# A change to a kernel

A Trainium2 kernel in raw Bass. Each change is traced through the code before it is run; then its result is given, and at the end why.

## The inputs

The reference program's inputs, by name, type and shape:

~~~text
x: float32 [8, 1024, 512]
ctx_512: float32 [8, 64, 256]
g_xattn: float32 [1]
g_ffn: float32 [1]
L0_xattn_Wq: float32 [512, 512]
L0_xattn_bq: float32 [512]
L0_xattn_Wk: float32 [256, 512]
L0_xattn_bk: float32 [512]
L0_xattn_Wv: float32 [256, 512]
L0_xattn_bv: float32 [512]
L0_xattn_Wo: float32 [512, 512]
L0_xattn_bo: float32 [512]
L0_ffn_ternary_weight: int32 [512, 512]
L0_ffn_bias: float32 [512]
L0_ffn_act_scale: float32 []
~~~

## The kernel

This version passes the check below. Parts that the changes do not touch are left out, as marked.

~~~python
from contextlib import ExitStack
import concourse.bass as bass
from concourse import mybir
P = 128
D = 512
HEADS = 16
DK = D // HEADS
B, L, KEYS, DI = 8, 1024, 64, 256
GT = 512
T = GT // P
G = B * L // GT
GPB = L // GT
C = D // P
HPC = P // DK
PAIRS = HEADS // 2
CI = DI // P
VW = 2 * DK + 2
WSCALE = 16.0
PSCALE_LN = 6 * 0.6931471805599453
SM_SCALE = float(DK) ** -0.5 / WSCALE
EPS = 1e-5
QB = 127.0
# ... lines 23 to 28 stand in the diff
I32 = mybir.dt.int32
ALU = mybir.AluOpType
# ... lines 31 to 33 left out
G0, G1 = G - 2, G - 1
B1 = G1 // GPB
def has(g):
    return not isinstance(g, int) or 0 <= g < G
def build(nc, x, ctx_in, g_x, g_f, wq, bq, wk, bk, wv, bv, wo, bo, wt, bias, act_scale, out):
    x_g = x.rearrange("b (g p t) d -> (b g) p t d", g=GPB, p=P)
    out_g = out.rearrange("b (g p t) d -> (b g) p t d", g=GPB, p=P)
    with ExitStack() as ctx:
        def sb(name, shape, dt):
            return ctx.enter_context(nc.sbuf_tensor(name, shape, dt))
        def sem(name):
            return ctx.enter_context(nc.semaphore(name))
        ps_score = ctx.enter_context(nc.psum_tensor("ps_score", [P, 2, 1024], F32))
        ps_proj = ctx.enter_context(nc.psum_tensor("ps_proj", [P, 2, 512], F32))
        ps_tr = ctx.enter_context(nc.psum_tensor("ps_tr", [P, 2, 512], F32))
        x_in = sb("x_in", [P, 2, T, D], F32)
        res = sb("res", [P, 2, T, D], F32)
        xn = sb("xn", [P, 2, D], F32)
        xn_hilo = sb("xn_hilo", [P, T, 2, D], F16)
# ... lines 53 to 60 left out
        pT_hi = sb("pT_hi", [P, PAIRS, GT], F16)
        pT_lo = sb("pT_lo", [P, PAIRS, GT], F16)
        rden = sb("rden", [P, T, HEADS], F32)
        att = sb("att", [P, T, D], F32)
        attT_hi = sb("attT_hi", [P, C, GT], F16)
        attT_lo = sb("attT_lo", [P, C, GT], F16)
        y = sb("y", [P, T, D], F32)
# ... lines 68 to 74 stand in the diff
        sum2 = sb("sum2", [P, T], F32)
        nmean2 = sb("nmean2", [P, T], F32)
        sq2 = sb("sq2", [P, T], F32)
        ve2 = sb("ve2", [P, T], F32)
        rstd2 = sb("rstd2", [P, T], F32)
        a2 = sb("a2", [P, T], F32)
        nb2 = sb("nb2", [P, T], F32)
# ... lines 82 to 85 left out
        wt_T = sb("wt_T", [P, C, D], BF16)
        kT_hi = sb("kT_hi", [P, C, B * KEYS], F16)
        kT_lo = sb("kT_lo", [P, C, B * KEYS], F16)
        v_all = sb("v_all", [P, B, D], F16)
# ... lines 90 to 96 stand in the diff
        bq_c = sb("bq_c", [P, C], F32)
        bk_c = sb("bk_c", [P, C], F32)
        bq16 = sb("bq16", [P, C], F32)
        bv_b = sb("bv_b", [P, D], F32)
# ... lines 101 to 104 left out
        consts = sb("consts", [P, 4], F32)
# ... lines 106 to 125 left out
        masks_zeroed, masks_ready, half_ready = sem("masks_zeroed"), sem("masks_ready"), sem("half_ready")
        zeroed, gates_ready, chain = sem("zeroed"), sem("gates_ready"), sem("chain")
        bq16_ready = sem("bq16_ready")
        wq_hi_ready, wq_ready, wo_hi_ready, wo_ready = (
            sem(n) for n in ("wq_hi_ready", "wq_ready", "wo_hi_ready", "wo_ready"))
# ... lines 131 to 136 stand in the diff
            sem(n) for n in ("kv_projected", "kv32_ready", "kv_hi_ready", "kv_split"))
        wtb_ready, wt_transposed, wt_ready = (sem(n) for n in ("wtb_ready", "wt_transposed", "wt_ready"))
        biases_ready = sem("biases_ready")
        st1_done, mv1_done, ve1_done, rstd1_done, ln1_done = (
            sem(n) for n in ("st1_done", "mv1_done", "ve1_done", "rstd1_done", "ln1_done"))
        xn_ready, xn_hi_ready, xn_split, xnT_ready = (
            sem(n) for n in ("xn_ready", "xn_hi_ready", "xn_split", "xnT_ready"))
        q_projected, qT_hi_ready, qT_ready = (sem(n) for n in ("q_projected", "qT_hi_ready", "qT_ready"))
        kb_ready, vb_ready = sem("kb_ready"), sem("vb_ready")
        max_scored, max_ready, max_transposed, maxT_ready = (
            sem(n) for n in ("max_scored", "max_ready", "max_transposed", "maxT_ready"))
        q_placed, max_spread, queries_seen = sem("q_placed"), sem("max_spread"), sem("queries_seen")
        scored, p32_ready, p_hi_ready, p_ready, p_last_ready = (
            sem(n) for n in ("scored", "p32_ready", "p_hi_ready", "p_ready", "p_last_ready"))
        pv_done, rden_ready, att_ready = sem("pv_done"), sem("rden_ready"), sem("att_ready")
        att_transposed, attT_hi_ready, attT_ready = (
            sem(n) for n in ("att_transposed", "attT_hi_ready", "attT_ready"))
        res_biased, wo_done, x1_ready = sem("res_biased"), sem("wo_done"), sem("x1_ready")
        nmean2_done, sq2_done, ve2_done, rstd2_done, a2_done, ln2_done = (
            sem(n) for n in ("nmean2_done", "sq2_done", "ve2_done", "rstd2_done", "a2_done", "ln2_done"))
        y_ready, yq_ready = sem("y_ready"), sem("yq_ready")
# ... lines 158 to 169 stand in the diff
                step(LOOP_START + 1 + 2 * it, it + 1, 0)
            for s in range(LOOP_END, LAST_STEP + 1):
                step(s, s // 2, s % 2)
        @block.sync
        def _(sp):
# ... lines 175 to 209 left out
            def place_queries(s, n):
                sp.wait_ge(qT_ready, C * (s + 1) + 2 * n + 2)
                if has(s):
                    sp.sem_inc(queries_seen, 1)
                    sp.wait_ge(scored, C * s + 2 * n + 2)
                for dst, row, src in ((q_hilo, 0, qT_hi), (q_hilo, 64, qT_lo), (q_max, 0, qT_hi)):
# ... lines 216 to 225 stand in the diff
                last_of_batch = slot == 1 and has(s) and has(s + 1)
                if has(s + 3):
# ... lines 228 to 234 left out
                for n in range(2):
                    if has(s - 1):
# ... lines 237 to 242 stand in the diff
                if last_of_batch:
                    sp.wait_ge(pv_done, T * (s + 1))
                    place_values(b + 1)
# ... lines 246 to 251 stand in the diff
                    sp.dma_start(v_all[row:row + KEYS, half_n:B:2, :],
                                 src[half_n * KEYS:(half_n + 1) * KEYS, :, :]).then_inc(v_moved, 16)
# ... lines 254 to 276 left out
        def _(pe):
# ... lines 278 to 281 left out
            def project_q(g, s, slot, c, ks=range(C)):
                if ks[0] > 0:
                    pass
                elif c >= 2:
                    pe.wait_ge(qT_ready, C * g + c - 1)
                elif has(s - 1):
                    pe.wait_ge(x1_ready, T * (s - 1) + c + 3)
                elif has(g - 1):
                    pe.wait_ge(qT_ready, C * (g - 1) + c + 3)
                if c == 0 and ks[0] == 0:
                    pe.wait_ge(xnT_ready, 32 * (g + 1))
                cs = slice(c * P, (c + 1) * P)
                for k in ks:
                    high, low = (xnT[:, slot, :, i, k, :] for i in range(2))
                    last = split_mm(ps_proj[:, c % 2, :],
                                    ((wq_hi[:, k, cs], high), (wq_hi[:, k, cs], low), (wq_lo[:, k, cs], high)),
                                    k == 0, k == C - 1)
                if ks[-1] == C - 1:
                    last.then_inc(q_projected, 1)
            def score_for_max(s, b, t):
# ... lines 302 to 311 stand in the diff
                last.then_inc(max_scored, 1)
            def transpose_max(s, half_n):
                if has(s - 1):
                    pe.wait_ge(attT_ready, T * (s - 1) + half_n + 3)
# ... lines 316 to 320 left out
            def score(s, c):
                if c >= 2:
                    pe.wait_ge(p_hi_ready, C * s + c - 1)
                else:
                    pe.wait_ge(max_ready, T * s + c + 3)
                pe.wait_ge(max_spread, C * s + c + 1)
                for j in range(2):
                    p = 2 * c + j
                    dst = ps_score[:, c % 2, j * GT:(j + 1) * GT]
                    pe.matmul(dst, kb_hi[:, p, :], q_hilo[:, p, :], start=True, stop=False)
                    last = pe.matmul(dst, kb_lo[:, p, :], q_max[:, p, :], start=False, stop=True)
# ... lines 332 to 338 stand in the diff
                    pe.wait_ge(p_ready, (C - 1) * (s + 1))
                    pe.wait_ge(p_last_ready, s + 1)
                    pe.wait_ge(vb_ready, 64 * (b + 1))
                ts = slice(t * P, (t + 1) * P)
                for p in range(PAIRS):
# ... lines 344 to 351 stand in the diff
                if t >= 2:
# ... lines 353 to 359 stand in the diff
            def project_out(g, s, t):
                if t >= 2:
                    pe.wait_ge(x1_ready, T * g + t - 1)
                pe.wait_ge(attT_ready, T * g + t + 1)
                ts = slice(t * P, (t + 1) * P)
                for k in range(C):
                    last = split_mm(ps_proj[:, t % 2, :],
# ... lines 367 to 381 left out
            def step(s, b, slot):
# ... lines 383 to 394 left out
                if has(s + 1):
                    project_q(s + 1, s, 1 - slot, 0, range(0, C // 2))
                if has(s):
                    transpose_max(s, 0)
# ... lines 399 to 411 stand in the diff
                    if has(s):
# ... lines 413 to 513 left out
        def _(act):
            def copy(dst, src, scale=1.0):
# ... lines 516 to 522 stand in the diff
                nc.scalar.activation(xn[:, t % 2, :], x_in[:, slot, t, :], ACT.Identity, scale=rstd1[:, slot, t:t + 1],
                                     bias=nb1[:, slot, t:t + 1]).then_inc(xn_ready, 1)
# ... lines 525 to 529 left out
            def high_qT(g, c):
                act.wait_ge(q_projected, C * g + c + 1)
                nc.scalar.activation(qT_hi[:, c, :], ps_proj[:, c % 2, :], ACT.Identity,
                                     bias=bq16[:, c:c + 1]).then_inc(qT_hi_ready, 1)
# ... lines 534 to 537 left out
            def probabilities(s, c):
                act.wait_ge(scored, C * s + c + 1)
                if c >= 2:
                    act.wait_ge(p_ready, (C - 1) * s + c - 1)
                elif has(s - 1):
                    if c == 0:
                        act.wait_ge(p_ready, (C - 1) * s)
                    else:
                        act.wait_ge(p_last_ready, s)
                nc.scalar.activation(p32[:, c % 2, :], ps_score[:, c % 2, :], ACT.Exp, scale=SM_SCALE,
                                     bias=PSCALE_LN).then_inc(p32_ready, 1)
                nc.scalar.activation(pT_hi[:, 2 * c:2 * c + 2, :].rearrange("p a n -> p (a n)"), ps_score[:, c % 2, :],
                                     ACT.Exp, scale=SM_SCALE, bias=PSCALE_LN).then_inc(p_hi_ready, 1)
            def deviation2(g, slot, t):
# ... lines 552 to 557 stand in the diff
                     ps_tr[:, t % 2, :].rearrange("p (c n) -> p c n", c=C)).then_inc(attT_hi_ready, 1)
            def step(s, b, slot):
# ... lines 560 to 568 left out
                for t in range(T):
# ... lines 570 to 572 left out
                    if t != T - 2 and has(s - 1):
                        deviation2(s - 1, 1 - slot, min(t + 1, T - 1))
# ... lines 575 to 593 stand in the diff
            act.wait_ge(wk_loaded, 16)
            copy(wk_hi, wk32, WSCALE).then_inc(wk_hi_ready, 1)
            act.wait_ge(ctx_transposed, 1)
            copy(ctxT_hi, ps_score[:, 0, :].rearrange("p (k n) -> p k n", k=CI)).then_inc(ctxT_hi_ready, 1)
# ... lines 598 to 641 left out
            probabilities(0, C - 1)
            high_attT(0, 0)
            high_attT(0, 1)
            run_steps(act, step)
# ... lines 646 to 666 stand in the diff
            links = [0]
            def link(ins):
# ... lines 669 to 686 stand in the diff
                V.bn_stats(st1[:, t, :], x_in[:, slot, t, :]).then_inc(st1_done, 1)
            def low_p_last(s):
                dve.wait_ge(p_hi_ready, C * (s + 1))
                V.tensor_tensor(pT_lo[:, PAIRS - 2:PAIRS, :].rearrange("p a n -> p (a n)"), p32[:, (C - 1) % 2, :],
                                pT_hi[:, PAIRS - 2:PAIRS, :].rearrange("p a n -> p (a n)"),
# ... lines 692 to 703 stand in the diff
                                       in1=qT_hi[:, c, :], op0=ALU.add, op1=ALU.subtract).then_inc(qT_ready, 1)
            def row_max(s, t):
                dve.wait_ge(max_scored, T * s + t + 1)
                V.tensor_reduce(nmax[:, t, :], ps_score[:, t % 2, :].rearrange("p (h k) -> p h k", k=KEYS),
                                AX_X, ALU.max, negate=True).then_inc(max_ready, 1)
            def add_attention(g, slot, t):
                dve.wait_ge(res_biased, T * g + t + 1)
                dve.wait_ge(wo_done, T * g + t + 1)
                V.scalar_tensor_tensor(out=res[:, slot, t, :], in0=ps_proj[:, t % 2, :], scalar=consts[:, 0:1],
                                       in1=res[:, slot, t, :], op0=ALU.mult, op1=ALU.add,
                                       accum_out=sum2[:, t:t + 1]).then_inc(x1_ready, 1)
# ... lines 715 to 744 stand in the diff
                V.scalar_tensor_tensor(out=res[:, slot, t, :], in0=ps_proj[:, t % 2, :], scalar=consts[:, 3:4],
# ... lines 746 to 821 stand in the diff
                if n >= 2:
                    dve.wait_ge(kv_split, n - 1)
                src = ps_score[:, 1, (n % 2) * 512:(n % 2 + 1) * 512]
# ... lines 825 to 839 left out
            stats1(1, 0, 0)
            stats1(1, 0, 1)
            shifted_kv(0)
# ... lines 843 to 867 stand in the diff
            shifted_kv(7)
# ... lines 869 to 891 stand in the diff
                row_max(0, t)
            low_qT(1, 1)
            for c in range(C):
                spread_max(0, c)
# ... lines 896 to 902 stand in the diff
            link(V.reciprocal(consts[:, 2:3], consts[:, 1:2]))
            link(V.tensor_tensor(consts[:, 3:4], gate[:, 1:2], consts[:, 1:2], ALU.mult))
            V.tensor_scalar(bo_b[:, :], bo_b[:, :], gate[:, 0:1], None, ALU.mult).then_inc(biases_ready, 1)
            V.tensor_scalar(bias_b[:, :], bias_b[:, :], gate[:, 1:2], None, ALU.mult).then_inc(biases_ready, 1)
# ... lines 907 to 918 left out
            def attention_of(g, slot, t):
                add_attention(g, slot, t)
                mean2(g, t)
# ... lines 922 to 925 left out
            attention_of(G0, 0, 0)
            row_max(G1, 2)
            row_max(G1, 3)
# ... lines 929 to 968 stand in the diff
        @block.gpsimd
        def _(pool):
            gp = nc.gpsimd
# ... lines 972 to 980 stand in the diff
                                 pT_hi[:, 2 * c:2 * c + 2, :].rearrange("p a n -> p (a n)"),
                                 ALU.subtract).then_inc(p_ready, 1)
            def bias_x(s, b, slot, t):
                if t == 0:
                    pool.wait_ge(res_loaded[slot], 16 * (b + 1))
                gp.tensor_tensor(res[:, slot, t, :], res[:, slot, t, :], bo_b[:, :], ALU.add).then_inc(res_biased, 1)
            def bias_x1(g, slot, t):
# ... lines 988 to 1010 stand in the diff
            gp.memset(kb_lo[:, :, :], 0.0).then_inc(masks_zeroed, 1)
# ... lines 1012 to 1015 left out
            selector = kb_lo[:, :, :].rearrange("p a (h k) -> p a h k", h=2)
            gp.affine_select(out=selector, in_=selector, compare_op=ALU.not_equal, fill=16.0, base=-64,
                             pattern=[[-2, PAIRS], [-1, 2], [0, KEYS]], channel_multiplier=1).then_inc(masks_ready, 1)
# ... lines 1019 to 1025 stand in the diff
            for n in range(C + B // 2):
                pool.wait_ge(kv_hi_ready, n + 1)
                dst, high = (kT_lo[:, n, :], kT_hi[:, n, :]) if n < C else (v2_lo[:, n - C, :], v2_hi[:, n - C, :])
# ... lines 1029 to 1037 stand in the diff
            pool.wait_ge(biases_ready, 2)
# ... lines 1039 to 1055 stand in the diff
          "L0_xattn_Wv", "L0_xattn_bv", "L0_xattn_Wo", "L0_xattn_bo", "L0_ffn_ternary_weight", "L0_ffn_bias",
          "L0_ffn_act_scale"]
# ... lines 1058 to 1075 left out
~~~

## The check

Each version is built for the chip and then run in the instruction-level simulator with its race detector on. The run must end, and the outputs must be finite and agree with the reference within bounds. A version can fail by a data race, a semaphore race, a deadlock, NaN or inf, wrong values, a read of memory that it has not written, or a refusal by the build. The simulator fills memory that was never written with NaN and refuses most reads of bytes that still belong to an earlier tile. The race detector takes semaphore waits and drains, with what follows from them, as order. Queue order serves between TensorE's matmuls and transposes, except in the row-tile case below; on another engine it does not order a compute instruction's write after an earlier compute instruction's read, whatever the distance. It also counts as data races, when nothing orders them, two engines on one PSUM bank and 32-partition quadrant, reads included; two matmuls from different row tiles of one tiling mode into one bank and quadrant; and two Pool instructions in which different Q7 cores both read or both write the same 16 partitions, the cores being counted from each operand's start partition. A wait on an engine's compute instruction covers its earlier compute instructions. Most reads of SBUF or PSUM bytes last written under another tensor's name are refused, padding included.

## Change 1, to the kernel above

~~~diff
--- before.py
+++ after.py
@@ -23,6 +23,7 @@
 MAGIC = 12582912.0
 FMAX = 3.0e38
 Q_MOVES = 16 * 12
+K_MOVES = 16 * 3 * HPC
 F32 = mybir.dt.float32
 F16 = mybir.dt.float16
 BF16 = mybir.dt.bfloat16
@@ -68,7 +69,7 @@
         yq = sb("yq", [P, T, D], BF16)
         yqT = sb("yqT", [P, T, C, P], BF16)
         st1 = sb("st1", [P, T, 6], F32)
-        mv1 = sb("mv1", [P, 4, T], F32)
+        mv1 = sb("mv1", [P, T, 2], F32)
         ve1 = sb("ve1", [P, T], F32)
         rstd1 = sb("rstd1", [P, 2, T], F32)
         nb1 = sb("nb1", [P, 2, T], F32)
@@ -90,7 +91,7 @@
         kb_hi = sb("kb_hi", [P, PAIRS, P], F16)
         kb_lo = sb("kb_lo", [P, PAIRS, P], F16)
         vb_hi = sb("vb_hi", [P, PAIRS, VW], F16)
-        vb_lo = sb("vb_lo", [P, PAIRS, 2 * DK], F16)
+        vb_lo = sb("vb_lo", [P, PAIRS, VW], F16)
         ident = sb("ident", [P, P], F32)
         identb = sb("identb", [P, P], BF16)
         half = sb("half", [P, T], F32)
@@ -131,6 +132,7 @@
         wk_hi_ready, wk_ready, wv_hi_ready, wv_ready = (
             sem(n) for n in ("wk_hi_ready", "wk_ready", "wv_hi_ready", "wv_ready"))
         v_moved, split_seen = sem("v_moved"), sem("split_seen")
+        stats_seen, rounded_seen = sem("stats_seen"), sem("rounded_seen")
         ctx_transposed, ctxT_hi_ready, ctxT_ready = (
             sem(n) for n in ("ctx_transposed", "ctxT_hi_ready", "ctxT_ready"))
         kv_projected, kv32_ready, kv_hi_ready, kv_split = (
@@ -158,12 +160,6 @@
         y_rounded, yqT_ready = sem("y_rounded"), [sem("yqT_ready0"), sem("yqT_ready1")]
         x1_biased, ffn_done, out_ready = sem("x1_biased"), sem("ffn_done"), sem("out_ready")
         block = ctx.enter_context(nc.Block())
-        def place_keys(b, copy):
-            for dst, row, src in ((kb_hi, 0, kT_hi), (kb_hi, 64, kT_hi), (kb_lo, 0, kT_lo)):
-                for j in range(HPC):
-                    row_j = row + j % 2 * DK
-                    copy(dst[row_j:row_j + DK, j // 2:PAIRS:2, j % 2 * KEYS:(j % 2 + 1) * KEYS],
-                         src[j * DK:(j + 1) * DK, :, bass.ts(b, KEYS)]).then_inc(kb_ready, 1)
         def run_steps(engine, step):
             with engine.Fori(0, (LOOP_END - LOOP_START) // 2) as it:
                 step(LOOP_START + 2 * it, it, 1)
@@ -216,10 +212,16 @@
                     for j in range(2):
                         sp.dma_start(dst[row:row + 64, 4 * n + j:4 * n + j + 3:2, :],
                                      src[64 * j:64 * j + 64, 2 * n:2 * n + 2, :]).then_inc(q_placed, 16)
+            def place_keys(b):
+                for dst, row, src in ((kb_hi, 0, kT_hi), (kb_hi, 64, kT_hi), (kb_lo, 0, kT_lo)):
+                    for j in range(HPC):
+                        row_j = row + j % 2 * DK
+                        sp.dma_start(dst[row_j:row_j + DK, j // 2:PAIRS:2, j % 2 * KEYS:(j % 2 + 1) * KEYS],
+                                     src[j * DK:(j + 1) * DK, :, bass.ts(b, KEYS)]).then_inc(kb_ready, 16)
             def place_values(b):
                 for dst, row in ((vb_hi, 0), (vb_lo, KEYS)):
                     for h in range(2):
-                        sp.dma_start(dst[h * KEYS:(h + 1) * KEYS, :, h * DK:(h + 1) * DK],
+                        sp.dma_start(dst[h * KEYS:(h + 1) * KEYS, :, h * (DK + 1):h * (DK + 1) + DK],
                                      v_all[row:row + KEYS, bass.ts(b, 1), :]
                                      .rearrange("p o (a e d) -> p (o a) e d", e=2, d=DK)[:, :, h, :]).then_inc(vb_ready, 16)
             def step(s, b, slot):
@@ -237,6 +239,9 @@
                         transpose_yq(s - 1, n)
                     if has(s + 1):
                         place_queries(s, n)
+                if last_of_batch:
+                    sp.wait_ge(scored, C * (s + 1))
+                    place_keys(b + 1)
                 if has(s - 1):
                     sp.wait_ge(out_ready, T * s)
                     sp.dma_start(out_g[s - 1], res[:, 1 - slot, :, :]).then_inc(out_stored[1 - slot], 16)
@@ -246,6 +251,8 @@
             transpose_xn(0, 0)
             sp.wait_ge(xn_ready, T)
             sp.dma_start(x_in[:, 0, :, :], x_g[2]).then_inc(x_loaded[0], 16)
+            sp.wait_ge(kv_split, C)
+            place_keys(0)
             sp.wait_ge(kv_split, C + B // 2)
             for half_n in range(2):
                 for row, src in ((0, v2_hi), (KEYS, v2_lo)):
@@ -302,10 +309,10 @@
                 if t >= 2:
                     pe.wait_ge(max_ready, T * s + t - 1)
                 elif has(s - 1):
-                    pe.wait_ge(att_ready, 2 * (T * (s - 1) + t + 3))
+                    pe.wait_ge(att_ready, T * (s - 1) + t + 3)
                 if t == 0:
                     pe.wait_ge(q_placed, Q_MOVES * (s + 1))
-                    pe.wait_ge(kb_ready, 3 * HPC * (b + 1))
+                    pe.wait_ge(kb_ready, K_MOVES * (b + 1))
                 for p in range(PAIRS):
                     last = pe.matmul(ps_score[:, t % 2, p * P:(p + 1) * P], q_hilo[:, p, t * P:(t + 1) * P],
                                      kb_hi[:, p, :], start=True, stop=True)
@@ -332,7 +339,7 @@
                 last.then_inc(scored, 1)
             def apply_v(s, b, t):
                 if t >= 2:
-                    pe.wait_ge(att_ready, 2 * (T * s + t - 1))
+                    pe.wait_ge(att_ready, T * s + t - 1)
                 else:
                     pe.wait_ge(p_hi_ready, C * s + t + 3)
                 if t == 0:
@@ -344,8 +351,7 @@
                     col = (p // 4) * 512 + (p % 4) * VW
                     dst = ps_score[:, t % 2, col:col + VW]
                     pe.matmul(dst, pT_hi[:, p, ts], vb_hi[:, p, :], start=True, stop=False)
-                    pe.matmul(dst[:, 0:2 * DK], pT_hi[:, p, ts], vb_lo[:, p, :], start=False, stop=False,
-                              skip_group_check=True)
+                    pe.matmul(dst, pT_hi[:, p, ts], vb_lo[:, p, :], start=False, stop=False)
                     last = pe.matmul(dst, pT_lo[:, p, ts], vb_hi[:, p, :], start=False, stop=True)
                 last.then_inc(pv_done, 1)
             def transpose_att(s, t):
@@ -353,7 +359,9 @@
                     pe.wait_ge(attT_ready, T * s + t - 1)
                 else:
                     pe.wait_ge(maxT_ready, 2 * s + t + 1)
-                pe.wait_ge(att_ready, 2 * (T * s + t + 1))
+                    if has(s - 1):
+                        pe.wait_ge(y_rounded, T * (s - 1) + t + 3)
+                pe.wait_ge(att_ready, T * s + t + 1)
                 for c in range(C):
                     last = pe.transpose(ps_tr[:, t % 2, c * P:(c + 1) * P], att[:, t, c * P:(c + 1) * P], ident[:, :])
                 last.then_inc(att_transposed, 1)
@@ -399,13 +407,11 @@
                     transpose_max(s, 1)
                 if has(s + 1):
                     project_q(s + 1, s, 1 - slot, 0, range(C // 2, C))
-                for c in range(C):
-                    if c in (1, 3) and has(s + 1):
-                        project_q(s + 1, s, 1 - slot, (c + 1) // 2)
-                    if has(s):
-                        score(s, c)
-                if has(s + 1):
-                    project_q(s + 1, s, 1 - slot, C - 1)
+                for n in range(2):
+                    score(s, 2 * n)
+                    score(s, 2 * n + 1)
+                    project_q(s + 1, s, 1 - slot, n + 1)
+                project_q(s + 1, s, 1 - slot, C - 1)
                 for t in range(T):
                     if has(s - 1):
                         feed_forward(s - 1, s, t)
@@ -516,7 +522,7 @@
                 return nc.scalar.activation(dst, src, ACT.Copy, scale=scale)
             def normalise(g, slot, t):
                 if t == 0:
-                    act.wait_ge(ln1_done, g + 1)
+                    act.wait_ge(ln1_done, T * (g + 1))
                 n = T * g + t - 1
                 if not isinstance(n, int) or n > 0:
                     act.wait_ge(xn_split, n)
@@ -552,6 +558,16 @@
                 act.wait_ge(nmean2_done, T * g + t + 1)
                 nc.scalar.activation(y[:, t, :], res[:, slot, t, :], ACT.Square, bias=nmean2[:, t:t + 1],
                                      accum_out=sq2[:, t:t + 1]).then_inc(sq2_done, 1)
+            def scaled_norm2(g, slot, t):
+                act.wait_ge(ln2_done, T * g + t + 1)
+                if t >= 2:
+                    act.wait_ge(y_rounded, T * g + t - 1)
+                elif has(g + 1):
+                    act.wait_ge(maxT_ready, 2 * (g + 1) + t + 1)
+                else:
+                    act.wait_ge(attT_ready, T * g + t + 3)
+                nc.scalar.activation(ps_tr[:, t % 2, :], res[:, slot, t, :], ACT.Identity, scale=a2[:, t:t + 1],
+                                     bias=nb2[:, t:t + 1]).then_inc(y_ready, 1)
             def high_attT(s, t):
                 act.wait_ge(att_transposed, T * s + t + 1)
                 copy(attT_hi[:, :, t * P:(t + 1) * P],
@@ -575,19 +591,20 @@
                 if has(s):
                     max_rows(s, 0)
                     max_rows(s, 1)
-                for c in range(C):
-                    if c in (0, 1, 3) and has(s + 1):
-                        high_qT(s + 1, (c + 1) // 2)
-                    if has(s):
-                        probabilities(s, c)
-                if has(s + 1):
-                    high_qT(s + 1, C - 1)
-                if slot == 1 and has(s) and has(s + 1):
-                    act.wait_ge(scored, C * (s + 1))
-                    place_keys(b + 1, copy)
-                if has(s):
-                    for t in range(2):
-                        high_attT(s, t)
+                scaled_norm2(s - 1, 1 - slot, 0)
+                scaled_norm2(s - 1, 1 - slot, 1)
+                high_qT(s + 1, 0)
+                probabilities(s, 0)
+                probabilities(s, 1)
+                high_qT(s + 1, 1)
+                scaled_norm2(s - 1, 1 - slot, 2)
+                probabilities(s, 2)
+                scaled_norm2(s - 1, 1 - slot, 3)
+                probabilities(s, 3)
+                high_qT(s + 1, 2)
+                high_qT(s + 1, 3)
+                for t in range(2):
+                    high_attT(s, t)
             def high_kv(n):
                 act.wait_ge(kv32_ready, n + 1)
                 copy(kT_hi[:, n, :] if n < C else v2_hi[:, n - C, :], kv32[:, n % 2, :]).then_inc(kv_hi_ready, 1)
@@ -646,21 +663,29 @@
             high_attT(G0, 2)
             high_attT(G0, 3)
             deviation2(G0, 0, 0)
+            deviation2(G0, 0, 1)
             max_rows(G1, 0)
             max_rows(G1, 1)
-            deviation2(G0, 0, 1)
+            scaled_norm2(G0, 0, 0)
+            scaled_norm2(G0, 0, 1)
             probabilities(G1, 0)
             deviation2(G0, 0, 2)
             probabilities(G1, 1)
             probabilities(G1, 2)
             deviation2(G0, 0, 3)
             probabilities(G1, 3)
-            high_attT(G1, 0)
-            high_attT(G1, 1)
-            high_attT(G1, 2)
-            high_attT(G1, 3)
-            for t in range(T):
-                deviation2(G1, 1, t)
+            scaled_norm2(G0, 0, 2)
+            scaled_norm2(G0, 0, 3)
+            for t in range(T):
+                high_attT(G1, t)
+            deviation2(G1, 1, 0)
+            deviation2(G1, 1, 1)
+            scaled_norm2(G1, 1, 0)
+            scaled_norm2(G1, 1, 1)
+            deviation2(G1, 1, 2)
+            deviation2(G1, 1, 3)
+            scaled_norm2(G1, 1, 2)
+            scaled_norm2(G1, 1, 3)
         @block.vector
         def _(dve):
             V = nc.vector
@@ -669,18 +694,13 @@
                 links[0] += 1
                 ins.then_inc(chain, 1)
                 dve.wait_ge(chain, links[0])
-            def variance(g, st, st_done, mv, mv_done, ve, ve_done):
-                dve.wait_ge(st_done, T * (g + 1))
-                V.tensor_tensor(mv[:, 1, :], st[:, :, 1], st[:, :, 4], ALU.subtract).then_inc(mv_done, 1)
-                V.scalar_tensor_tensor(out=mv[:, 2, :], in0=st[:, :, 2], scalar=EPS * D, in1=st[:, :, 5],
-                                       op0=ALU.add, op1=ALU.add).then_inc(mv_done, 1)
-                V.tensor_tensor(mv[:, 0, :], st[:, :, 1], st[:, :, 4], ALU.add).then_inc(mv_done, 1)
-                dve.wait_ge(mv_done, 4 * g + 1)
-                V.scalar_tensor_tensor(out=mv[:, 3, :], in0=mv[:, 1, :], scalar=0.25, in1=mv[:, 1, :],
-                                       op0=ALU.mult, op1=ALU.mult).then_inc(mv_done, 1)
-                dve.wait_ge(mv_done, 4 * (g + 1))
-                V.scalar_tensor_tensor(out=ve[:, :], in0=mv[:, 2, :], scalar=1.0 / D, in1=mv[:, 3, :],
-                                       op0=ALU.mult, op1=ALU.add).then_inc(ve_done, 1)
+            def variance(g):
+                dve.wait_ge(st1_done, T * (g + 1))
+                dve.sem_inc(stats_seen, 1)
+                for t in range(T):
+                    V.bn_aggr(mv1[:, t, :], st1[:, t, :]).then_inc(mv1_done, 1)
+                dve.wait_ge(mv1_done, T * (g + 1))
+                V.tensor_scalar(ve1[:, :], mv1[:, :, 1], EPS, None, ALU.add).then_inc(ve1_done, 1)
             def stats1(b1, slot, t):
                 if t == 0:
                     dve.wait_ge(x_loaded[slot], 16 * b1)
@@ -692,12 +712,9 @@
                                 ALU.subtract).then_inc(p_last_ready, 1)
             def shift1(g, slot):
                 dve.wait_ge(rstd1_done, g + 1)
-                V.scalar_tensor_tensor(out=nb1[:, slot, :], in0=mv1[:, 0, :], scalar=-0.5, in1=rstd1[:, slot, :],
-                                       op0=ALU.mult, op1=ALU.mult).then_inc(ln1_done, 1)
-            def low_xn(g, t):
-                dve.wait_ge(xn_hi_ready, T * g + t + 1)
-                V.tensor_tensor(xn_hilo[:, t, 1, :], xn[:, t % 2, :], xn_hilo[:, t, 0, :],
-                                ALU.subtract).then_inc(xn_split, 1)
+                for t in range(T):
+                    V.tensor_scalar(nb1[:, slot, t:t + 1], mv1[:, t, 0:1], rstd1[:, slot, t:t + 1], -1.0,
+                                    ALU.mult, ALU.mult).then_inc(ln1_done, 1)
             def low_qT(g, c):
                 dve.wait_ge(qT_hi_ready, C * g + c + 1)
                 V.scalar_tensor_tensor(out=qT_lo[:, c, :], in0=ps_proj[:, c % 2, :], scalar=bq16[:, c:c + 1],
@@ -715,30 +732,26 @@
             def mean2(g, t):
                 dve.wait_ge(x1_ready, T * g + t + 1)
                 V.tensor_scalar(nmean2[:, t:t + 1], sum2[:, t:t + 1], -1.0 / D, None, ALU.mult).then_inc(nmean2_done, 1)
-            def variance2(g, part=0, tiles=slice(0, T)):
-                dve.wait_ge(sq2_done, T * g + tiles.stop)
-                V.tensor_scalar(ve2[:, tiles], sq2[:, tiles], 1.0 / D, EPS, ALU.mult, ALU.add).then_inc(ve2_done, 1)
+            def variance2(g, n):
+                dve.wait_ge(sq2_done, T * g + 2 * n + 2)
+                V.tensor_scalar(ve2[:, 2 * n:2 * n + 2], sq2[:, 2 * n:2 * n + 2], 1.0 / D, EPS,
+                                ALU.mult, ALU.add).then_inc(ve2_done, 1)
             def spread_max(s, c):
                 dve.wait_ge(maxT_ready, 2 * (s + 1))
                 V.tensor_copy(q_max[64:64 + HEADS, 2 * c:2 * c + 2, :],
                               nmaxT[:, :].unsqueeze(1).broadcast_to([HEADS, 2, GT])).then_inc(max_spread, 1)
-            def shift2(g, part=0, tiles=slice(0, T)):
-                dve.wait_ge(rstd2_done, g + part + 1)
-                V.tensor_scalar(a2[:, tiles], rstd2[:, tiles], consts[:, 2:3], None, ALU.mult).then_inc(a2_done, 1)
-                dve.wait_ge(a2_done, g + part + 1)
-                V.tensor_tensor(nb2[:, tiles], nmean2[:, tiles], a2[:, tiles], ALU.mult).then_inc(ln2_done, 1)
-            def scaled_norm2(g, slot, t):
-                if t == 0:
-                    dve.wait_ge(ln2_done, g + 1)
-                V.tensor_scalar(y[:, t, :], res[:, slot, t, :], a2[:, t:t + 1], nb2[:, t:t + 1],
-                                ALU.mult, ALU.add).then_inc(y_ready, 1)
-            def quantise(g, n):
+            def shift2(g, n):
+                dve.wait_ge(rstd2_done, 2 * g + n + 1)
+                V.tensor_scalar(a2[:, 2 * n:2 * n + 2], rstd2[:, 2 * n:2 * n + 2], consts[:, 2:3], None,
+                                ALU.mult).then_inc(a2_done, 1)
+                dve.wait_ge(a2_done, 2 * g + n + 1)
                 for t in (2 * n, 2 * n + 1):
-                    dve.wait_ge(y_ready, T * g + t + 1)
-                    V.tensor_scalar(yq[:, t, :], y[:, t, :], MAGIC, MAGIC, ALU.add, ALU.subtract).then_inc(y_rounded, 1)
-                dve.wait_ge(y_rounded, T * g + 2 * n + 2)
-                tiles = yq[:, 2 * n:2 * n + 2, :]
-                V.tensor_scalar(tiles, tiles, QB, -QB, ALU.min, ALU.max).then_inc(yq_ready, 1)
+                    V.tensor_scalar(nb2[:, t:t + 1], nmean2[:, t:t + 1], a2[:, t:t + 1], None,
+                                    ALU.mult).then_inc(ln2_done, 1)
+            def round_y(g, t):
+                dve.wait_ge(y_ready, T * g + t + 1)
+                V.tensor_scalar(yq[:, t, :], ps_tr[:, t % 2, :], MAGIC, MAGIC, ALU.add,
+                                ALU.subtract).then_inc(y_rounded, 1)
             def add_ffn(g, slot, t):
                 dve.wait_ge(x1_biased, T * g + t + 1)
                 dve.wait_ge(ffn_done, T * g + t + 1)
@@ -746,76 +759,61 @@
                                        in1=res[:, slot, t, :], op0=ALU.mult, op1=ALU.add).then_inc(out_ready, 1)
             def divide(s, t):
                 dve.wait_ge(pv_done, T * s + t + 1)
-                banks = [ps_score[:, t % 2, n * 512:n * 512 + 4 * VW].rearrange("p (a w) -> p a w", w=VW)
-                         for n in range(2)]
-                for n in range(2):
-                    V.reciprocal(rden[:, t, 8 * n:8 * n + 8].rearrange("p (a h) -> p a h", h=2),
-                                 banks[n][:, :, 2 * DK:VW]).then_inc(rden_ready, 1)
-                for n in range(2):
-                    dve.wait_ge(rden_ready, 2 * (T * s + t) + n + 1)
-                    last = V.tensor_tensor(att[:, t, n * 256:(n + 1) * 256].rearrange("p (a h d) -> p a h d", h=2, d=DK),
-                                    banks[n][:, :, 0:2 * DK].rearrange("p a (h d) -> p a h d", h=2),
-                                    rden[:, t, 8 * n:8 * n + 8].rearrange("p (a h) -> p a h", h=2).unsqueeze(3)
-                                    .broadcast_to([P, 4, 2, DK]), ALU.mult).then_inc(att_ready, 1)
+                heads = (ps_score[:, t % 2, :].rearrange("p (n w) -> p n w", n=2)[:, :, 0:4 * VW]
+                         .rearrange("p n (h e) -> p n h e", e=DK + 1))
+                den = rden[:, t, :].rearrange("p (n h) -> p n h", n=2)
+                V.reciprocal(den, heads[:, :, :, DK]).then_inc(rden_ready, 1)
+                dve.wait_ge(rden_ready, T * s + t + 1)
+                V.tensor_tensor(att[:, t, :].rearrange("p (n h d) -> p n h d", n=2, d=DK), heads[:, :, :, 0:DK],
+                                den.unsqueeze(3).broadcast_to([P, 2, 8, DK]), ALU.mult).then_inc(att_ready, 1)
             def low_attT(s, t):
                 dve.wait_ge(attT_hi_ready, T * s + t + 1)
                 cols = slice(t * P, (t + 1) * P)
                 V.tensor_tensor(attT_lo[:, :, cols], ps_tr[:, t % 2, :].rearrange("p (c n) -> p c n", c=C),
                                 attT_hi[:, :, cols], ALU.subtract).then_inc(attT_ready, 1)
             def step(s, b, slot):
+                add_attention(s - 1, 1 - slot, 0)
+                mean2(s - 1, 0)
+                row_max(s, 0)
+                low_attT(s - 1, 2)
+                row_max(s, 1)
+                low_attT(s - 1, 3)
+                add_attention(s - 1, 1 - slot, 1)
+                mean2(s - 1, 1)
+                row_max(s, 2)
+                add_attention(s - 1, 1 - slot, 2)
+                mean2(s - 1, 2)
+                variance2(s - 1, 0)
+                row_max(s, 3)
+                add_attention(s - 1, 1 - slot, 3)
+                mean2(s - 1, 3)
+                shift2(s - 1, 0)
+                for c in range(C):
+                    spread_max(s, c)
+                variance2(s - 1, 1)
+                round_y(s - 1, 0)
+                round_y(s - 1, 1)
+                low_qT(s + 1, 0)
+                shift2(s - 1, 1)
+                if has(s + 3):
+                    for t in range(2):
+                        stats1(b + (slot + 3) // 2 + 1, 1 - slot, t)
+                low_qT(s + 1, 1)
+                if has(s + 3):
+                    for t in range(2, T):
+                        stats1(b + (slot + 3) // 2 + 1, 1 - slot, t)
+                    variance(s + 3)
+                round_y(s - 1, 2)
+                round_y(s - 1, 3)
+                low_qT(s + 1, 2)
+                low_p_last(s)
+                low_qT(s + 1, 3)
                 for t in range(T):
-                    if has(s - 1):
-                        add_attention(s - 1, 1 - slot, t)
-                        mean2(s - 1, t)
-                    if t == 1 and has(s + 2):
-                        low_xn(s + 2, 0)
-                    if t == 0 and has(s):
-                        row_max(s, 0)
-                    if t == 0 and has(s - 1):
-                        low_attT(s - 1, 2)
-                    if t < T - 1 and has(s):
-                        row_max(s, t + 1)
-                    if t == 0 and has(s - 1):
-                        low_attT(s - 1, 3)
-                    if t > 0 and has(s + 2):
-                        low_xn(s + 2, t)
-                if has(s - 1):
-                    variance2(s - 1)
-                for c in range(C):
-                    if has(s):
-                        spread_max(s, c)
-                    if c == 0 and has(s - 1):
-                        shift2(s - 1)
-                    if c == 1 and has(s - 1):
-                        scaled_norm2(s - 1, 1 - slot, 0)
-                        scaled_norm2(s - 1, 1 - slot, 1)
-                    if c == 1 and has(s + 1):
-                        low_qT(s + 1, 0)
-                for c in range(C):
-                    if has(s + 1) and 0 < c < C - 1:
-                        low_qT(s + 1, c)
-                    if has(s + 3):
-                        for t in ((0,), (1, 2), (3,), ())[c]:
-                            stats1(b + (slot + 3) // 2 + 1, 1 - slot, t)
-                        if c == 2:
-                            variance(s + 3, st1, st1_done, mv1, mv1_done, ve1, ve1_done)
-                    if c < 2 and has(s - 1):
-                        quantise(s - 1, c)
-                        if c == 0:
-                            for t in range(2, T):
-                                scaled_norm2(s - 1, 1 - slot, t)
-                if has(s):
-                    low_p_last(s)
-                if has(s + 1):
-                    low_qT(s + 1, C - 1)
-                for t in range(T):
-                    if has(s - 1):
-                        add_ffn(s - 1, 1 - slot, t)
+                    add_ffn(s - 1, 1 - slot, t)
                     if t == 1 and has(s + 3):
                         shift1(s + 3, 1 - slot)
-                    if has(s):
-                        divide(s, t)
-                    if has(s) and t >= 2:
+                    divide(s, t)
+                    if t >= 2:
                         low_attT(s, t - 2)
             def shifted_kv(n):
                 dve.wait_ge(kv_projected, n + 1)
@@ -843,25 +841,21 @@
             stats1(1, 0, 2)
             stats1(1, 0, 3)
             shifted_kv(1)
-            variance(0, st1, st1_done, mv1, mv1_done, ve1, ve1_done)
+            variance(0)
             shifted_kv(2)
             dve.wait_ge(wv_hi_ready, 1)
             low_weight(wv_lo, wv32, wv_hi).then_inc(wv_ready, 1)
             shift1(0, 0)
             shifted_kv(3)
-            low_xn(0, 0)
-            low_xn(0, 1)
             dve.wait_ge(bv_loaded, 16)
             shifted_kv(4)
             for k in range(C):
                 if k == 2:
-                    stats1(1, 1, 0)
-                    for t in (2, 3):
-                        low_xn(0, t)
-                        stats1(1, 1, t - 1)
+                    for t in range(3):
+                        stats1(1, 1, t)
                     shifted_kv(5)
                     stats1(1, 1, 3)
-                    variance(1, st1, st1_done, mv1, mv1_done, ve1, ve1_done)
+                    variance(1)
                 dve.wait_ge(wq_hi_ready, k + 1)
                 low_weight(wq_lo[:, k, :], wq32[:, k, :], wq_hi[:, k, :]).then_inc(wq_ready, 1)
             shifted_kv(6)
@@ -869,23 +863,14 @@
             shift1(1, 1)
             dve.wait_ge(small_loaded, 16 * 6)
             V.tensor_scalar(bq16[:, :], bq_c[:, :], WSCALE, None, ALU.mult).then_inc(bq16_ready, 1)
-            low_xn(1, 0)
-            low_xn(1, 1)
             dve.wait_ge(wt_loaded, 16)
             V.tensor_scalar(wtb, wt32, -1.0, None, ALU.add).then_inc(wtb_ready, 1)
-            low_xn(1, 2)
-            low_xn(1, 3)
             for c in range(C):
                 stats1(2, 0, c)
                 if c == C - 1:
-                    variance(2, st1, st1_done, mv1, mv1_done, ve1, ve1_done)
+                    variance(2)
                 low_qT(0, c)
             shift1(2, 0)
-            dve.wait_ge(zeroed, 6)
-            dve.wait_ge(kv_split, C)
-            place_keys(0, V.tensor_copy)
-            for t in range(T):
-                low_xn(2, t)
             row_max(0, 0)
             low_qT(1, 0)
             for t in range(1, T):
@@ -896,7 +881,7 @@
             low_qT(1, 2)
             for t in range(T):
                 stats1(2, 1, t)
-            variance(3, st1, st1_done, mv1, mv1_done, ve1, ve1_done)
+            variance(3)
             dve.wait_ge(gates_ready, 1)
             link(V.tensor_scalar(consts[:, 0:1], gate[:, 0:1], 1.0 / WSCALE, None, ALU.mult))
             link(V.tensor_scalar(consts[:, 1:2], sc_in[:, 2:3], 1e-5, FMAX, ALU.max, ALU.min))
@@ -929,40 +914,38 @@
             attention_of(G0, 0, 1)
             for c in range(C):
                 spread_max(G1, c)
+            variance2(G0, 0)
             attention_of(G0, 0, 2)
+            shift2(G0, 0)
+            round_y(G0, 0)
+            round_y(G0, 1)
             attention_of(G0, 0, 3)
-            variance2(G0)
+            variance2(G0, 1)
+            shift2(G0, 1)
             low_p_last(G1)
+            round_y(G0, 2)
+            round_y(G0, 3)
             for t in range(T):
                 divide(G1, t)
                 if t >= 2:
                     low_attT(G1, t - 2)
-            shift2(G0)
-            for t in range(T):
-                scaled_norm2(G0, 0, t)
-            quantise(G0, 0)
             low_attT(G1, 2)
             low_attT(G1, 3)
-            quantise(G0, 1)
-            for t in range(3):
-                attention_of(G1, 1, t)
-            halves = slice(0, 2), slice(2, 4)
-            variance2(G1, 0, halves[0])
+            attention_of(G1, 1, 0)
+            attention_of(G1, 1, 1)
+            variance2(G1, 0)
+            shift2(G1, 0)
+            attention_of(G1, 1, 2)
+            dve.wait_ge(yqT_ready[0], 16 * (G0 + 1))
+            round_y(G1, 0)
+            round_y(G1, 1)
             attention_of(G1, 1, 3)
-            shift2(G1, 0, halves[0])
-            scaled_norm2(G1, 1, 0)
-            scaled_norm2(G1, 1, 1)
-            dve.wait_ge(yqT_ready[0], 16 * (G0 + 1))
-            quantise(G1, 0)
-            variance2(G1, 1, halves[1])
-            add_ffn(G0, 0, 0)
-            shift2(G1, 1, halves[1])
-            dve.wait_ge(ln2_done, G1 + 2)
-            for t in range(2, T):
-                scaled_norm2(G1, 1, t)
+            variance2(G1, 1)
+            shift2(G1, 1)
             dve.wait_ge(yqT_ready[1], 16 * (G0 + 1))
-            quantise(G1, 1)
-            for t in range(1, T):
+            round_y(G1, 2)
+            round_y(G1, 3)
+            for t in range(T):
                 add_ffn(G0, 0, t)
             for t in range(T):
                 add_ffn(G1, 1, t)
@@ -972,9 +955,19 @@
             def rsqrt1(g, slot):
                 pool.wait_ge(ve1_done, g + 1)
                 gp.tensor_tensor(rstd1[:, slot, :], ve1[:, :], half[:, :], ALU.pow).then_inc(rstd1_done, 1)
-            def rsqrt2(g, part=0, tiles=slice(0, T)):
-                pool.wait_ge(ve2_done, g + part + 1)
+            def rsqrt2(g, n):
+                pool.wait_ge(ve2_done, 2 * g + n + 1)
+                tiles = slice(2 * n, 2 * n + 2)
                 gp.tensor_tensor(rstd2[:, tiles], ve2[:, tiles], half[:, tiles], ALU.pow).then_inc(rstd2_done, 1)
+            def low_xn(g, t):
+                pool.wait_ge(xn_hi_ready, T * g + t + 1)
+                gp.tensor_tensor(xn_hilo[:, t, 1, :], xn[:, t % 2, :], xn_hilo[:, t, 0, :],
+                                 ALU.subtract).then_inc(xn_split, 1)
+            def clip_y(g, n):
+                pool.wait_ge(y_rounded, T * g + 2 * n + 2)
+                pool.sem_inc(rounded_seen, 1)
+                tiles = yq[:, 2 * n:2 * n + 2, :].rearrange("p t d -> p (t d)")
+                gp.tensor_scalar(tiles, tiles, QB, -QB, ALU.min, ALU.max).then_inc(yq_ready, 1)
             def low_p(s, c):
                 pool.wait_ge(p_hi_ready, C * s + c + 1)
                 gp.tensor_tensor(pT_lo[:, 2 * c:2 * c + 2, :].rearrange("p a n -> p (a n)"), p32[:, c % 2, :],
@@ -988,23 +981,27 @@
                 pool.wait_ge(y_ready, T * g + t + 1)
                 gp.tensor_tensor(res[:, slot, t, :], res[:, slot, t, :], bias_b[:, :], ALU.add).then_inc(x1_biased, 1)
             def step(s, b, slot):
-                if has(s - 1):
-                    rsqrt2(s - 1)
-                for c in range(C - 1):
-                    if has(s):
-                        low_p(s, c)
-                    if c == 0 and has(s - 1):
-                        bias_x1(s - 1, 1 - slot, 0)
-                if has(s - 1):
-                    bias_x1(s - 1, 1 - slot, 1)
+                if has(s + 2):
+                    low_xn(s + 2, 0)
+                    low_xn(s + 2, 1)
+                    low_xn(s + 2, 2)
+                rsqrt2(s - 1, 0)
+                if has(s + 2):
+                    low_xn(s + 2, 3)
+                rsqrt2(s - 1, 1)
+                low_p(s, 0)
+                clip_y(s - 1, 0)
+                low_p(s, 1)
+                bias_x1(s - 1, 1 - slot, 0)
+                bias_x1(s - 1, 1 - slot, 1)
+                low_p(s, 2)
+                clip_y(s - 1, 1)
+                bias_x1(s - 1, 1 - slot, 2)
+                bias_x1(s - 1, 1 - slot, 3)
                 if has(s + 3):
                     rsqrt1(s + 3, 1 - slot)
-                if has(s - 1):
-                    bias_x1(s - 1, 1 - slot, 2)
-                    bias_x1(s - 1, 1 - slot, 3)
-                if has(s):
-                    for t in range(T):
-                        bias_x(s, b, slot, t)
+                for t in range(T):
+                    bias_x(s, b, slot, t)
             gp.memset(half[:, :], -0.5).then_inc(half_ready, 1)
             gp.memset(ident[:, :], 0.0).then_inc(masks_zeroed, 1)
             gp.memset(identb[:, :], 0.0).then_inc(masks_zeroed, 1)
@@ -1019,7 +1016,7 @@
             for block_ in (kb_hi, q_max, vb_lo, vb_hi):
                 gp.memset(block_[:, :, :], 0.0).then_inc(zeroed, 1)
             pool.wait_ge(zeroed, 4)
-            gp.memset(vb_hi[0:KEYS, :, 2 * DK:2 * DK + 1], 1.0).then_inc(zeroed, 1)
+            gp.memset(vb_hi[0:KEYS, :, DK:DK + 1], 1.0).then_inc(zeroed, 1)
             gp.memset(vb_hi[KEYS:P, :, 2 * DK + 1:VW], 1.0).then_inc(zeroed, 1)
             pool.wait_ge(zeroed, 6)
             pool.wait_ge(half_ready, 1)
@@ -1029,9 +1026,15 @@
                 gp.tensor_tensor(dst, kv32[:, n % 2, :], high, ALU.subtract).then_inc(kv_split, 1)
                 if n == 1:
                     rsqrt1(0, 0)
+                if 2 <= n < 6:
+                    low_xn(0, n - 2)
                 if n == 5:
                     rsqrt1(1, 1)
+            for t in range(T):
+                low_xn(1, t)
             rsqrt1(2, 0)
+            for t in range(T):
+                low_xn(2, t)
             for c in range(C - 1):
                 low_p(0, c)
             rsqrt1(3, 1)
@@ -1039,17 +1042,21 @@
             for t in range(T):
                 bias_x(0, 0, 0, t)
             run_steps(pool, step)
-            for c in range(C - 1):
-                low_p(G1, c)
-            rsqrt2(G0)
+            rsqrt2(G0, 0)
+            low_p(G1, 0)
+            clip_y(G0, 0)
+            low_p(G1, 1)
+            low_p(G1, 2)
+            rsqrt2(G0, 1)
+            clip_y(G0, 1)
             for t in range(T):
                 bias_x(G1, B1, 1, t)
-            bias_x1(G0, 0, 0)
-            bias_x1(G0, 0, 1)
-            rsqrt2(G1, 0, slice(0, 2))
-            bias_x1(G0, 0, 2)
-            rsqrt2(G1, 1, slice(2, 4))
-            bias_x1(G0, 0, 3)
+            for t in range(T):
+                bias_x1(G0, 0, t)
+            rsqrt2(G1, 0)
+            clip_y(G1, 0)
+            rsqrt2(G1, 1)
+            clip_y(G1, 1)
             for t in range(T):
                 bias_x1(G1, 1, t)
 INPUTS = ["x", "ctx_512", "g_xattn", "g_ffn", "L0_xattn_Wq", "L0_xattn_bq", "L0_xattn_Wk", "L0_xattn_bk",
~~~

### Trace

1. Hunks in order.
- `K_MOVES` = 16*3*4 = 192. `mv1` becomes [P,T,2]. `vb_lo` widens to VW = 66. `stats_seen` and `rounded_seen` are new.
- `place_keys` moves to sync DMAs on `kb_ready`. `place_values` uses columns h*33.
- PE: `att_ready` counts drop their factor 2, `apply_v` uses full-width `vb_lo`, `transpose_att` gains a `y_rounded` wait, and scores and `project_q` are reordered.
- ACT: `scaled_norm2` arrives and writes `ps_tr`. The step and the tail are reordered.
- DVE: `bn_aggr` variance, per-column `shift1`, halved `variance2`/`shift2`, `round_y`, one reciprocal and one multiply in `divide`. `low_xn`, the clip and the key copies leave.
- Pool: `low_xn` and `clip_y` arrive, `rsqrt2` is halved, and the ones column moves to DK.

2. Value layout. Head h=0 occupies columns 0..31 with its one at 32; h=1 occupies 33..64 with its one at 65. The memsets `DK:DK + 1` on partitions 0..63 and `2 * DK + 1:VW` on 64..127 match. `heads` cuts 4*66 = 264 columns per bank into 8 groups of 33, with the denominator at index 32. Bank n holds pairs 4n..4n+3, so heads 8n..8n+7; `att` splits as n*256+h*32, which agrees. `vb_lo` columns 32 and 65 remain zero from its memset, so the new full-width matmul adds zero there. The pairs of one bank run their start/stop groups one after another, so no `first_mm` cuts into an open sum. The layout is consistent.

3. `att_ready`. `divide` now gives one increment per tile. `score_for_max` t=0 waits T*(s-1)+3, which is `divide(s-1,2)`, the last reader of slot 0. `apply_v` t=2 waits T*s+1. `transpose_att` waits T*s+t+1. `rden_ready` counts T*s+t+1 likewise. All printed users changed together.

4. Are the keys placed on zeroed memory? `sp.wait_ge(kv_split, C)` waits on Pool subtractions that come after `pool.wait_ge(zeroed, 6)` and after the selector was built, and which themselves waited for `kv_hi_ready`. So kb zeros, the selector, `kT_hi` and `kT_lo` are all covered. Rows 64..79 of `kb_lo` stay, since low keys go only to rows 0..63. Later batches wait `scored, C * (s + 1)`, past every PE read of the old keys. Twelve DMAs add 192, and PE waits the full 192*(b+1); the next batch starts only after that total was consumed.

5. The removed `dve.wait_ge(zeroed, 6)`: does `spread_max` still follow the `q_max` memset? `maxT_ready` needs the max transposes, these need `score_for_max`, and that waits `kb_ready`, whose DMAs follow `kv_split`. The order survives.

6. First norm. `bn_aggr` yields mean and variance; `mv1[:, :, 1]` plus EPS goes to `ve1`; nb1 = mean*rstd*(-1). Counts for g=0: `mv1_done` 4, `ln1_done` 4, and `normalise` waits T*(g+1) = 4. May `stats1` overwrite `st1` too early? `variance` ends with a wait on all its `bn_aggr`, so no. Is `mv1` rewritten under `shift1`? In the loop, the `rden_ready` wait in the following `divide` covers the earlier DVE reads. In the prologue, `nb1[0]` is rewritten for g=2 only after `rstd1_done` 3, and Pool gave that after `low_xn(0,3)` had waited for ACT's normalise. This order stands without DVE's own `low_xn`.

7. `ps_tr` sharing, s=5, g=4. `scaled_norm2(4,0)` waits `maxT_ready` 2*5+1 = 11, the reading of bank 0 by `max_rows(5,0)`. t=2 waits `y_rounded` 17, so `round_y(4,0)` has read bank 0. `transpose_att(5,0)` waits `y_rounded` 16+3 = 19, that is `round_y(4,2)`. `transpose_max(6,0)` waits `attT_ready` 23, `low_attT(5,2)`. For G1, `has(G)` is false and t=0 waits T*G1+3, `low_attT(G1,2)`, also bank 0. ACT writes fp32 and DVE reads one PSUM input, which the Trainium skill's PSUM page allows. No bank is left with two engines unordered.

8. Second norm statistics. `ve2_done`, `rstd2_done` and `a2_done` all run 2g+n+1; `ln2_done` gives four per g and ACT waits T*g+t+1. a2 and nb2 are rewritten a group later, after DVE waited `y_ready` of all four tiles in `round_y`. `nmean2` read by `shift2` is followed by DVE's own `rden_ready` waits before the next `mean2`. `bias_x1` changes `res` only after `y_ready`, ACT's read.

9. `yq`. `clip_y` waits T*g+2n+2 of `y_rounded`. In the loop, DVE's `add_ffn` of the previous group waited `ffn_done`, behind the yq transposes. In the tail, `add_ffn(G0)` comes later, but the `yqT_ready[0]` and `[1]` waits precede `round_y(G1,0)` and `round_y(G1,2)`. Each half is guarded.

10. Deadlock in a loop step? Pool begins with `low_xn(s+2,0..2)`. ACT's `normalise` t=2 follows `deviation2` t=0, which needs `mean2(s-1,0)`; DVE issues that before `variance2(s-1,0)`. `variance2` needs deviations 0 and 1 only. `rsqrt2(s-1,0)` then frees `shift2(s-1,0)`. DVE's `add_attention` 3 and `mean2` 3 precede `shift2(0)`, so `deviation2` 3 is served before `max_rows`. After `spread_max`, `variance2(s-1,1)` has its deviations. ACT's `scaled_norm2` 0 and 1 have `ln2_done`; PE's `score` 0 and 1 have `max_spread`; `high_qT` 0 frees `low_qT` 0, then `shift2(1)`. `probabilities` 2 needs `low_p` 0, before `clip_y(0)`. `probabilities` 3 needs `low_p` 1, behind `clip_y(0)`, whose `round_y` 0,1 are done. `project_q` c=2 needs `low_qT` 0, c=3 `low_qT` 1, both earlier. `round_y` 2,3 need `scaled_norm2` 2,3, ahead of `high_qT` 2. No cycle appears.

11. Tail. `variance2(G0,1)` needs `deviation2` 3, behind `probabilities(G1,2)`, which needs Pool's `low_p(G1,0)`, directly after `rsqrt2(G0,0)`. `probabilities(G1,3)` needs `low_p` 1 behind `clip_y(G0,0)`, fed by `round_y` 0,1 earlier on DVE. `rsqrt2(G0,1)` follows `low_p` 2, served by `probabilities` 2. `bias_x(G1)` comes before `add_attention(G1)`. `add_attention(G1,3)` precedes `add_ffn(G0,0)` as before, so `ps_proj` consumers keep their order.

12. Prologue. `low_xn(0,0)` at n=2 needs `rsqrt1(0,0)` at n=1, issued already. `low_xn(0,1)` sits behind `kv_hi_ready` 4, so it matters that ACT issues `high_kv(3)` before `normalise(0,3)`; those ACT lines are left out. DVE's `shifted_kv(5)` needs `kv_split` 4, given before `low_xn(0,1)`. `rsqrt1(1,1)` at n=5 needs `variance(1)` after `shifted_kv(5)`, reachable.

13. The unguarded steps use s-1, s and s+1. The tail starts with G1's scores and G0's attention, so the last step is G0 and s+1 = G1 is valid.

14. Weighing: no printed fault was found. The riskiest new access is ACT's write into `ps_tr`, closed against PE by `pe.wait_ge(y_rounded, T * (s - 1) + t + 3)`. What remains open is the unseen ACT prologue order. The forecast is a pass.

Verdict before the run: it passes the check (chance of passing: 79 in 100).

### Result

The version passed the check. It also gave the right result on a Trainium2 chip.

## Why change 1 passed

A near version failed with a data race:

~~~text
RaceCondition: Single-core race (core 0)
WRITE(ps_tr) without proper synchronization with prior op READ(ps_tr) which is Activation instruction #83, but this WRITE is only synchronized with Activation instructions through #79.
Prior Instruction I-2858 : ACT Activation wait:S[max_transposed]>=R[Activation_tmp_2855] out=[dt.float16@nmaxT_set:[[512, 16], [1, 256]]] in=[dt.bfloat16@ps_tr_set:[[2048, 16], [1, 256]], 0, 0.0625, 0] func=ActivationFunctionType.Copy  update:S[maxT_ready]++1
[cut]
~~~

From that version to this one:

~~~diff
--- before.py
+++ after.py
@@ -133,4 +133,5 @@
             sem(n) for n in ("wk_hi_ready", "wk_ready", "wv_hi_ready", "wv_ready"))
         v_moved, split_seen = sem("v_moved"), sem("split_seen")
+        stats_seen, rounded_seen = sem("stats_seen"), sem("rounded_seen")
         ctx_transposed, ctxT_hi_ready, ctxT_ready = (
             sem(n) for n in ("ctx_transposed", "ctxT_hi_ready", "ctxT_ready"))
@@ -562,4 +563,8 @@
                 if t >= 2:
                     act.wait_ge(y_rounded, T * g + t - 1)
+                elif has(g + 1):
+                    act.wait_ge(maxT_ready, 2 * (g + 1) + t + 1)
+                else:
+                    act.wait_ge(attT_ready, T * g + t + 3)
                 nc.scalar.activation(ps_tr[:, t % 2, :], res[:, slot, t, :], ACT.Identity, scale=a2[:, t:t + 1],
                                      bias=nb2[:, t:t + 1]).then_inc(y_ready, 1)
@@ -692,4 +697,5 @@
             def variance(g):
                 dve.wait_ge(st1_done, T * (g + 1))
+                dve.sem_inc(stats_seen, 1)
                 for t in range(T):
                     V.bn_aggr(mv1[:, t, :], st1[:, t, :]).then_inc(mv1_done, 1)
@@ -960,4 +966,5 @@
             def clip_y(g, n):
                 pool.wait_ge(y_rounded, T * g + 2 * n + 2)
+                pool.sem_inc(rounded_seen, 1)
                 tiles = yq[:, 2 * n:2 * n + 2, :].rearrange("p t d -> p (t d)")
                 gp.tensor_scalar(tiles, tiles, QB, -QB, ALU.min, ALU.max).then_inc(yq_ready, 1)
~~~

The easiest place to break is the new write of `ps_tr` in `scaled_norm2`. For `t` below 2, in every group but the last, its bank was last read on the same engine: `max_rows` copies the transposed maxima from `ps_tr` to `nmaxT` and raises `maxT_ready`. Both run on ACT, but the check's rule is that outside TensorE queue order does not order a compute instruction's write after an earlier compute instruction's read.

The passing line is `act.wait_ge(maxT_ready, 2 * (g + 1) + t + 1)`. For g = 4, t = 0 it waits for 11, the first half's increment in step 5. For G1, whose successor does not exist, `act.wait_ge(attT_ready, T * g + t + 3)` waits past `low_attT(G1, t + 2)`, which itself waited for `high_attT`'s read of that bank.

The near version lacked both branches. Its message names the read: I-2858, ACT, `ps_tr` to `nmaxT`, update `maxT_ready`, Activation #83, while the write is synchronized only through #79. The writer is not printed; it is likely `scaled_norm2` with t = 0 or 1. For `t >= 2` the wait on `y_rounded` was already there. The `stats_seen` and `rounded_seen` increments also differ, but the message does not bear on them. What the near version does on a chip: not run.

The trace in hindsight. Step 7 decided it: it gives `maxT_ready` 2*5+1 = 11 and ties it to `max_rows(5,0)`, and it covers G1 by `attT_ready`. It does not say that reader and writer share ACT's queue, and that this queue's order does not cover the pair, which is why it needs a wait or an explicit drain. Step 14 names another wait as the closing one, the PE's on `y_rounded`; that guards a real pair, but not the one the near run exposed.

Steps 10, 12 and 13 rest partly on left-out lines: where ACT issues `normalise` in the loop, the order of its prologue, and the loop bounds. The result settles the doubt left in step 14: the run ended, on the chip too, so the prologue does not deadlock.

To carry over. When a change makes an engine write PSUM bytes that the same engine read earlier, look for a wait or an explicit drain covering that read, in every branch including the last group, since outside TensorE this check does not take queue order alone as ordering a compute instruction's write after an earlier compute instruction's read.
